# A change to a kernel

A Trainium2 kernel in raw Bass. Each change is traced through the code before it is run; then its result is given, and at the end why.

## The inputs

From the reference program:

~~~python
kernel_name = 'mk_seq_preln_d1_jaxref_r8_7d34bc'
_drawn_inputs = setup_inputs
def setup_inputs(seed: int=0):
    np.random.seed(seed)
    _w = jnp.asarray
    def _L0_attn_setup():
        import jax, jax.numpy as jnp
        import numpy as np
        key = jax.random.key(seed)
        k1, k2, k3 = jax.random.split(key, 3)
        N, S, D = (8, 256, 128)
        x = jax.random.normal(k1, (N, S, D), dtype=jnp.float32)
        std = np.sqrt(2.0 / D).astype(np.float32)
        w_lhs = jax.random.normal(k2, (1, 1, D), dtype=jnp.float32) * std
        w_rhs = jax.random.normal(k3, (1, 1, D), dtype=jnp.float32) * std
        return {'x': x, 'w_lhs': w_lhs, 'w_rhs': w_rhs}
    _L0_attn_in = _L0_attn_setup()
    def _L0_ffn_setup():
        import math
        import jax, jax.numpy as jnp
        import numpy as np
        TOP_K = 2
        _GELU_C = math.sqrt(2.0 / math.pi)
        def gelu_new(x):
            return 0.5 * x * (1.0 + jnp.tanh(_GELU_C * (x + 0.044715 * x * x * x)))
        key = jax.random.key(seed)
        ks = jax.random.split(key, 6)
        B, T, C, E, H = (2, 256, 128, 8, 512)
        s_in = 1.0 / math.sqrt(C)
        s_hid = 1.0 / math.sqrt(H)
        return {'x': jax.random.normal(ks[0], (B, T, C), dtype=jnp.float32), 'router_w': jax.random.normal(ks[1], (E, C), dtype=jnp.float32) * s_in, 'w_fc': jax.random.normal(ks[2], (E, C, H), dtype=jnp.float32) * s_in, 'b_fc': jax.random.normal(ks[3], (E, H), dtype=jnp.float32) * 0.02, 'w_proj': jax.random.normal(ks[4], (E, H, C), dtype=jnp.float32) * s_hid, 'b_proj': jax.random.normal(ks[5], (E, C), dtype=jnp.float32) * 0.02}
    _L0_ffn_in = _L0_ffn_setup()
    _d = {'L0_attn_x': _L0_attn_in['x'], 'L0_attn_w_lhs': _L0_attn_in['w_lhs'], 'L0_attn_w_rhs': _L0_attn_in['w_rhs'], 'L0_ffn_router_w': _L0_ffn_in['router_w'], 'L0_ffn_w_fc': _L0_ffn_in['w_fc'], 'L0_ffn_b_fc': _L0_ffn_in['b_fc'], 'L0_ffn_w_proj': _L0_ffn_in['w_proj'], 'L0_ffn_b_proj': _L0_ffn_in['b_proj']}
    _x0 = _d['L0_attn_x']
    _d['L0_attn_x'] = jax.random.normal(jax.random.fold_in(jax.random.key(seed), 1), (4, 1024, 128), dtype=_x0.dtype)
    del _x0
    return _d
def setup_inputs(seed=0):
    import zlib
    import numpy as np
    out = dict(_drawn_inputs(seed))
    spreads = {}
    factors = {'L0_ffn_b_fc': 6.116, 'L0_ffn_b_proj': 4.093}
    for name, (base, spread) in spreads.items():
        noise = np.random.default_rng([zlib.crc32(name.encode()), seed]).standard_normal(out[name].shape)
        drawn = base * np.exp(spread * noise) if base else spread * noise
        out[name] = jnp.asarray(drawn.astype(out[name].dtype))
    for name, factor in factors.items():
        out[name] = (out[name] * factor).astype(out[name].dtype)
    return out
~~~

## The kernel

This version passes the check below. Parts that the changes do not touch are left out, as marked.

~~~python
import math
from contextlib import ExitStack
import concourse.bass as bass
from concourse import mybir
P = 128
F32 = mybir.dt.float32
F32R = mybir.dt.float32r
F16 = mybir.dt.float16
U32 = mybir.dt.uint32
I32 = mybir.dt.int32
ALU = mybir.AluOpType
ACT = mybir.ActivationFunctionType
# ... lines 13 to 17 left out
def preln_attention_moe(nc, x, w_lhs, w_rhs, router_wT, w_fc, b_fc, w_proj, b_proj, out):
    NT = x.shape[1]
    D = x.shape[2]
    E = router_wT.shape[1]
    HID = w_fc.shape[2]
    HC = HID // P
    B = 4
    BT = NT // B
    S = BT * P
    N = NT * P
    K = 2
    ROW = D + 4
    NUMBER, FIRST_EXPERT, GATES = D, D + 1, D + 2
    H = 2
    W = H * P
    NB = 8
    FULL = 3 * NB
    NTILES = FULL + (K * N + E * (P - 1)) // P - H * FULL
    TURNS = -(-NTILES // NB)
    NTABLE = TURNS * NB
    for n in (2, 3, 4):
        assert (K * n * S - E * (W - 1)) // W >= (n - 1) * NB
    GROUPS = [slice(0, NB), slice(NB, 2 * NB), slice(2 * NB, FULL), slice(FULL, NTABLE)]
    ORDER = list(range(FULL - 4))
# ... lines 42 to 46 left out
    assert sorted(ORDER) == list(range(NTILES))
    NH = 4
    NR = 2 * NB
# ... lines 50 to 53 left out
    with ExitStack() as ctx:
# ... lines 55 to 58 left out
        TU = BT // 2
# ... lines 60 to 109 left out
        slots_in = sb("slots_in", [P, NB * H * ROW], F32)
# ... lines 111 to 138 left out
        before = sb("before", [P, P], F16)
# ... lines 140 to 158 left out
        digit = sb("digit", [P, NB], F32)
        digits = sb("digits", [P, TURNS, NB], F32)
        turn_number = sb("turn_number", [P, TURNS], F32)
        turn_experts = sb("turn_experts", [P, TURNS], I32)
# ... lines 163 to 168 left out
        xs_all = slots_in[:, :].rearrange("p (a h r) -> p a h r", a=NB, h=H)
        xs = [xs_all[:, a, :, :] for a in range(NB)]
# ... lines 171 to 176 left out
        row_gate = sb("row_gate", [P, NB, H], F32)
        gate_parts = sb("gate_parts", [P, NB, K, H], F32)
        chosen_row = sb("chosen_row", [P, NB, H], F32)
        bank = [ctx.enter_context(nc.psum_tensor(f"bank{i}", [P, 512], F32)) for i in range(2)]
# ... lines 181 to 199 left out
        wpr_in = sem("wpr_in")
# ... lines 201 to 231 left out
        again_shifted = sem("again_shifted")
# ... lines 233 to 267 left out
        table_made = sem("table_made")
        xs_in = [sem(f"xs_in{a}") for a in range(NB)]
        xT_made = sem("xT_made")
        first_turned = sem("first_turned")
        stepped = sem("stepped")
# ... lines 273 to 289 left out
        EXPS = 2 * BT
# ... lines 291 to 321 left out
        def exp_at(b, n):
            return EXPS * b + n + 1
# ... lines 324 to 332 left out
        def make_table(eng, link, settle, group):
            of = GROUPS[group]
            last_group = group + 1 == len(GROUPS)
# ... lines 336 to 354 left out
            if group == 0:
# ... lines 356 to 375 left out
            if not last_group:
                settle()
                link(eng.tensor_scalar(capped[:, :, :], per_expert[:, 1:3, :], float(NB), None, ALU.min))
                yield
            settle()
            if group:
# ... lines 382 to 390 left out
            link(eng.tensor_tensor(chosen[:, of, :, :], past[:, of, :].unsqueeze(2).to_broadcast([P, n, 2, E]),
                                   per_expert[:, 0:2, :].unsqueeze(1).to_broadcast([P, n, 2, E]), ALU.mult))
            yield
            settle()
            link(eng.tensor_reduce(sums[:, of, :], chosen[:, of, :, :], AX_X, ALU.add))
            yield
            settle()
            link(eng.tensor_scalar(e_, e_, float(E - 1), None, ALU.min))
            yield
            settle()
            link(eng.scalar_tensor_tensor(out=row, in0=sums[:, of, 1], scalar=float(-w), in1=at, op0=ALU.mult, op1=ALU.add))
            yield
            settle()
            link(eng.tensor_tensor(last, row, sums[:, of, 0], ALU.min))
            yield
            settle()
            link(eng.tensor_tensor(skipped[:, of], row, last, ALU.subtract))
            yield
            settle()
            link(eng.tensor_tensor(spare_row[:, of, 0:h], skipped[:, of].unsqueeze(2).to_broadcast([P, n, h]),
                                   (small_place if last_group else place)[:, :].unsqueeze(1).to_broadcast([P, n, h]), ALU.is_gt))
            yield
            settle()
            link(eng.tensor_tensor(spare_row[:, of, 0:h], spare_row[:, of, 0:h], spare[:, of, 0:h], ALU.mult))
            yield
            settle()
            turns = slice(of.start // NB, of.stop // NB)
            link(eng.tensor_tensor(digits[:, turns, :], e_.rearrange("p (i a) -> p i a", a=NB),
                                   digit[:, :].unsqueeze(1).to_broadcast([P, n // NB, NB]), ALU.mult))
            yield
            settle()
            link(eng.tensor_reduce(turn_number[:, turns], digits[:, turns, :], AX_X, ALU.add))
            yield
            settle()
            link(eng.tensor_copy(turn_experts[:, turns], turn_number[:, turns]))
            yield
            settle()
            if group == 0:
                link(eng.tensor_tensor(used[:, :], capped[:, 1, :], capped[:, 0, :], ALU.subtract))
                yield
                settle()
            elif not last_group:
                link(eng.tensor_tensor(used[:, :], used[:, :], capped[:, 1, :], ALU.add))
                yield
                settle()
                link(eng.tensor_tensor(used[:, :], used[:, :], capped[:, 0, :], ALU.subtract))
                yield
                settle()
            eng.scalar_tensor_tensor(out=tile_start[:, of], in0=e_, scalar=float(N), in1=last, op0=ALU.mult, op1=ALU.add).then_inc(table_made, 1)
        def halves_of(k):
            return H if ORDER[k] < FULL else 1
        def returned_by(k):
            return 16 * sum(halves_of(j) for j in range(k % NR, k, NR))
        def run_each_tile(load_experts, step, lag, between):
            opened = set()
            for k in range(NTILES):
                turn = ORDER[k] // NB
                if turn not in opened:
                    if 0 < turn < len(GROUPS):
                        between(turn)
                    load_experts(turn)
                    opened.add(turn)
                step(k, k % NB)
            for k in range(NTILES, NTILES + lag):
                step(k, k % NB)
        DIGIT = E.bit_length() - 1
        def no_experts(turn):
# ... lines 458 to 464 stand in the diff
            return (digits[turn] >> (DIGIT * place)) & (E - 1)
        def up_ps(k, c):
            return sc_ps[:, 2 * (k % 2) + c // 2, (c % 2) * W:(c % 2) * W + halves_of(k) * P]
        def tile_there(k):
            return 0 <= k < NTILES
# ... lines 470 to 476 stand in the diff
        @block.sync
        def _(sp):
            sp.dma_start(res[:, 0:TU, :], x[:, 0:TU, :]).then_inc(x0_in, 16)
            sp.dma_start(res[:, TU:BT, :], x[:, TU:BT, :]).then_inc(x_in[0], 16)
            sp.dma_start(w_d[:, 0:1], w_lhs).then_inc(w_in, 16)
            sp.dma_start(w_d[:, 1:2], w_rhs).then_inc(w_in, 16)
            sp.dma_start(rwT[:, :], router_wT).then_inc(rw_in, 16)
            for b in range(1, B):
                sp.dma_start(res[:, b * BT:(b + 1) * BT, :], x[:, b * BT:(b + 1) * BT, :]).then_inc(x_in[b], 16)
            sp.dma_start(bfc[:, :, :], b_fc).then_inc(small_in, 16)
            sp.dma_start(bpr[:, :, :], b_proj.unsqueeze(0).to_broadcast([P, E, D])).then_inc(small_in, 16)
            sp.dma_start(raw_fc[:, :], w_fc.rearrange("c e h -> c (e h)")).then_inc(wfc_in, 16)
            sp.dma_start(raw_proj[:, :], w_proj.rearrange("p e c d -> p (e c d)")).then_inc(wpr_in, 16)
            sp.wait_ge(emptied, 32)
            for a in range(2):
                sp.wait_ge(dispatched[a], 16 * K * BT)
            sp.wait_ge(table_made, 1)
            def more_dispatched(group):
                if group < 3:
                    sp.wait_ge(dispatched[group - 1], 16 * K * 2 * BT)
                sp.wait_ge(table_made, group + 1)
            def load(k, a):
                rows = halves_of(k) * P
                start = sp.value_load(tile_start[0:1, ORDER[k]:ORDER[k] + 1], min_val=0, max_val=E * N - rows)
                if k >= NB:
                    if k < NB + 3:
                        sp.wait_ge(stepped, turned_at(k - NB))
                    sp.wait_ge(row_made, k - NB + 2)
                sp.dma_start(xs[a][:, 0:halves_of(k), :],
                             slots[bass.ds(start, rows), :].rearrange("(p h) r -> p h r", h=halves_of(k))).then_inc(xs_in[a], 16)
            run_each_tile(no_experts, load, 0, more_dispatched)
            for a in range(NR):
                sp.wait_ge(returned[a], 16 * sum(halves_of(k) for k in range(a, NTILES, NR)))
            both = results[0:K * N, :].rearrange("(p t k) d -> p t (k d)", p=P, k=K)
            for u in range(2 * B):
                half = (raw_fc, raw_proj)[u // 4][:, :].rearrange("p (t x) -> p t x", x=K * D)
                sp.dma_start(half[:, (u % 4) * TU:(u % 4 + 1) * TU, :], both[:, u * TU:(u + 1) * TU, :]).then_inc(results_in[u], 16)
            for u in range(2 * B):
                sp.wait_ge(added, u + 1)
                sp.dma_start(out[:, u * TU:(u + 1) * TU, :], res[:, u * TU:(u + 1) * TU, :]).then_inc(stored, 16)
            sp.wait_ge(stored, 16 * 2 * B)
        @block.gpsimd
        def _(pool):
            for m in (ident, ident16):
                pool.memset(m[:, :], 0.0).then_inc(consts, 1)
            pool.memset(minus_half[:, :], -0.5).then_inc(consts, 1)
            pool.memset(euler[:, :], math.e).then_inc(consts, 1)
            pool.iota(expert_id[:, :, :], pattern=[[0, BT], [1, E]], base=0, channel_multiplier=0,
                      allow_small_or_imprecise_dtypes=True).then_inc(consts, 1)
            pool.iota(region[:, :], pattern=[[N, E]], base=0, channel_multiplier=0,
                      allow_small_or_imprecise_dtypes=True).then_inc(consts, 1)
            pool.iota(next_slot[:, :], pattern=[[N, E]], base=0, channel_multiplier=0,
                      allow_small_or_imprecise_dtypes=True).then_inc(consts, 1)
            pool.iota(row_id[:, :], pattern=[[K, NT]], base=0, channel_multiplier=K * NT,
                      allow_small_or_imprecise_dtypes=True).then_inc(consts, 1)
            for of in GROUPS:
                pool.iota(tile_id[:, of], pattern=[[1, of.stop - of.start]], base=0, channel_multiplier=0,
                          allow_small_or_imprecise_dtypes=True).then_inc(consts, 1)
                pool.iota(tile_at[:, of], pattern=[[P if of.start == FULL else W, of.stop - of.start]], base=0, channel_multiplier=0,
                          allow_small_or_imprecise_dtypes=True).then_inc(consts, 1)
            for zeros in ends:
                pool.memset(zeros[:, 0:E], 0.0).then_inc(consts, 1)
            for a in range(NB):
                ins = pool.memset(digit[:, a:a + 1], float(E ** a))
            ins.then_inc(consts, 1)
            pool.iota(place[:, :], pattern=[[1, H]], base=0, channel_multiplier=H,
# ... lines 543 to 700 left out
            def step(k, a):
                for i in LAST_SCATTERS.get(k, ()):
                    dispatch(B - 1, i)
                if k >= 4:
                    if k < NTILES - 6:
                        pool.wait_ge(stepped, up_at(k))
                    give_back(k - 4, (k - 4) % NR)
            run_each_tile(no_experts, step, 4, lambda group: None)
        @block.scalar
        def _(act):
            def normalise(u, t):
                act.wait_ge(shift_made, u + 1)
                b = u // 2
                if b >= 2:
                    act.wait_ge(av_done, attended_at(EXPS * (b - 1) - 1))
# ... lines 716 to 730 left out
            def exponent(b, n):
                m = EXPS * b + n
                if n < SHIFTS:
                    act.wait_ge(shifted, shifted_at(b, n))
                else:
                    act.wait_ge(again_shifted, TU * b + n - SHIFTS + 1)
# ... lines 737 to 743 left out
                if u >= 1:
                    act.wait_ge(h2lo_made, u)
                scale = rstd2[:, b % 2, (u % 2) * TU + t:(u % 2) * TU + t + 1]
                bias = shift2[:, u % 2, t:t + 1]
                act.activation(h2[:, t, :], res[:, n, :], ACT.Identity, bias=bias, scale=scale).then_inc(h2_made, 1)
            def high_h2(u):
                act.wait_ge(h2_made, TU * (u + 1))
                b = u // 2
                if b >= 2:
                    act.wait_ge(dispatched[b % 2], 16 * K * BT * (b // 2))
                high = stage[:, b % 2, (u % 2) * TU:(u % 2 + 1) * TU, :].bitcast(F16)[:, :, 0:D]
                act.activation(high, h2[:, :, :], ACT.Copy).then_inc(h2hi_made, 1)
            def split_weights(i):
                raw, hi, lo = piece(i)
                if i == 0:
                    act.wait_ge(scales_made, 1)
                act.activation(hi, raw, ACT.Copy, scale=scale_up[:, 0:1])
                act.activation(raw, raw, ACT.Copy, scale=scale_up[:, 0:1]).then_inc(w_scaled, 1)
            act.wait_ge(rw_in, 16)
            act.activation(rw_hi, rwT[:, :], ACT.Copy).then_inc(rwhi_made, 1)
            for t in range(TU):
                normalise(0, t)
            act.wait_ge(w_made, 1)
            for u in range(2):
                high_parts(u)
            for b in range(B):
                if b == 1:
                    split_weights(0)
                    split_weights(1)
                keep_again(b, 0)
                if b == 1:
                    split_weights(2)
                keep_again(b, 1)
                if b >= 1:
                    make_h2(2 * b - 2, 0)
                    make_h2(2 * b - 2, 1)
                keep_again(b, 2)
                if b >= 1:
                    make_h2(2 * b - 2, 2)
                keep_again(b, 3)
                if b >= 1:
                    make_h2(2 * b - 2, 3)
                keep_rows(2 * b)
                for n in range(BT):
                    exponent(b, n)
                    if n == 0 and b >= 1:
                        high_h2(2 * b - 2)
                    if n in (1, 2, 3, 4) and b + 1 < B:
                        u, t = divmod(2 * (n - 1), TU)
                        normalise(2 * b + 2 + u, t)
                        normalise(2 * b + 2 + u, t + 1)
                    if n in (3, 5) and b == 1:
                        split_weights((n + 3) // 2)
                    if n in (3, 5, 7) and b == B - 2:
                        split_weights((n + 7) // 2)
                    if n >= BT - 2 and b >= 1:
                        for t in (0, 1) if n == BT - 2 else (2, 3):
                            make_h2(2 * b - 1, t)
                        if n == BT - 1:
                            high_h2(2 * b - 1)
                keep_rows(2 * b + 1)
                for n in range(BT, EXPS):
                    if n == BT + 1 and b + 1 < B:
                        high_parts(2 * b + 2)
                    if n == BT + 5 and b + 1 < B:
                        high_parts(2 * b + 3)
                    exponent(b, n)
# ... lines 811 to 817 stand in the diff
                n = 2 * halves_of(k) * P
                act.activation(xT[:, a % NH, 0:n], bank[a % 2][:, :].bitcast(F16)[:, 0:n], ACT.Copy).then_inc(xT_made, 1)
            def gelu(k, a):
                e = expert_of(digits, k)
                act.wait_ge(stepped, up_at(k))
                if k >= NH:
                    act.wait_ge(*down_done(k - NH))
                for c in range(HC):
                    ins = act.activation(hid[:, a % NH, c, 0:halves_of(k) * P], up_ps(k, c), ACT.Gelu_apprx_tanh,
                                         bias=bfc[:, e, c:c + 1], scale=scale_down[:, 0:1])
                ins.then_inc(gelu_done, 1)
            def step(k, a):
                if tile_there(k + 2):
                    copy_xT(k + 2, (a + 2) % NB)
                if tile_there(k):
                    gelu(k, a)
                if k < 2:
                    make_h2(2 * B - 2, 2 + k)
                    if k == 1:
                        high_h2(2 * B - 2)
                if 2 <= k < 6:
                    make_h2(2 * B - 1, k - 2)
                    if k == 5:
                        high_h2(2 * B - 1)
            act.activation(gelu_ready[:, :], scale_down[:, 0:1], ACT.Gelu_apprx_tanh)
            act.wait_ge(table_made, 1)
            copy_xT(0, 0)
            copy_xT(1, 1)
            for t in range(2):
                make_h2(2 * B - 2, t)
            run_each_tile(expert_loader(act, digits), step, 0, lambda group: act.wait_ge(table_made, group + 1))
        @block.tensor
        def _(pe):
            def stay_busy(n):
                for _ in range(n):
                    pe.matmul(av_ps[:, 1, :], busy[:, 0:P], busy[:, :], start=True, stop=True, skip_group_check=True)
            pe.wait_ge(busy_made, 1)
            stay_busy(20)
            pe.wait_ge(consts, N_CONSTS)
            def turn_h(u):
                b = u // 2
                o = bank[u % 2 if u < 2 else 0]
                for t in range(TU):
                    pe.wait_ge(*normalised(u, t))
                    mm = pe.transpose(o[:, t * P:(t + 1) * P], h_aug[:, b % 2, (u % 2) * TU + t, 0:D], ident[:, :])
                mm.then_inc(h_turned, 1)
            def parts_made(u):
                pe.wait_ge(hThi_made, u + 1)
                pe.wait_ge(qhi_made, u + 1)
                pe.wait_ge(hTlo_made, u + 1)
                pe.wait_ge(qlo_made, u + 1)
            def score(b, n):
                r, c = BLOCKS[n]
                rows = slice(r * P, (r + 1) * P)
                cols = slice(c * HALF, (c + 1) * HALF)
                a = b % 2
                o = block_bank(n)
                pe.matmul(o, q_hi[:, a, rows], hT_hi[:, a, cols], start=True, stop=False, skip_group_check=True)
                pe.matmul(o, q_hi[:, a, rows], hT_lo[:, a, cols], start=False, stop=False, skip_group_check=True)
                mm = pe.matmul(o, q_lo[:, a, rows], hT_hi[:, a, cols], start=False, stop=True, skip_group_check=True)
                if n in SCORED:
                    mm.then_inc(scored, 1)
            def turn_negs(u):
                pe.wait_ge(negs_made, u + 1)
                for t in range(TU):
                    mm = pe.transpose(bank[0][:, t * P:(t + 1) * P], neg_cols[:, t, :], ident[:, :])
                mm.then_inc(neg_turned, 1)
# ... lines 885 to 888 left out
            def attend(b, n, parts=range(TU)):
                m = EXPS * b + n
                if 0 in parts:
                    pe.wait_ge(exp_made, m + 1)
                for t in parts:
                    mm = pe.matmul(att[:, t, 0:AUG], probT[:, m % RING, t * P:(t + 1) * P], h_aug[:, b % 2, exp_rows(n), :],
                                   start=(n % BT == 0 and t % 2 == 0), stop=(n % BT == BT - 1), skip_group_check=True)
                if m % GROUP == GROUP - 1 and TU - 1 in parts:
                    mm.then_inc(av_done, 1)
# ... lines 898 to 924 left out
            for b in range(B):
# ... lines 926 to 932 left out
                else:
                    pe.wait_ge(again_shifted, TU * b)
                    for t in range(TU):
                        attend(b - 1, 12, (t,))
                        route(b, (t,))
                    parts_made(2 * b + 1)
                    for t in range(TU):
                        attend(b - 1, 13, (t,))
# ... lines 941 to 951 left out
                if b >= 1:
                    attend(b - 1, 14)
# ... lines 954 to 960 left out
                if b >= 1:
                    attend(b - 1, 15)
# ... lines 963 to 968 left out
                if b == 0:
                    route(0, range(5, BT))
                pe.wait_ge(rows_made, 2 * b + 1)
                shift_scores(0)
                pe.wait_ge(max_made, maxed_at(b, 8))
                shift_scores(1)
                score(b, 9)
                shift_scores(2)
                pe.wait_ge(exp_made, exp_at(b, 0))
                score(b, 10)
                if b >= 1:
                    pe.wait_ge(res_made, 2 * b)
                    pe.wait_ge(lgpart_made, 2 * b)
                else:
                    pe.wait_ge(hrw_kept, 1)
                attend(b, 0)
                pe.wait_ge(max_made, maxed_at(b, 9))
                shift_scores(3)
                if b == B - 1:
                    pe.wait_ge(exp_made, exp_at(b, 1))
                    rank_round(ROUNDS_BY[b - 1] - 2)
                attend(b, 1)
                pe.wait_ge(exp_made, exp_at(b, 1))
                if b == B - 1:
                    pe.wait_ge(ranks_kept, ROUNDS_BY[b - 1] - 1)
                score(b, 11)
                shift_scores(4)
                pe.wait_ge(exp_made, exp_at(b, 2))
                score(b, 12)
                attend(b, 2)
                pe.wait_ge(max_made, maxed_at(b, 11))
                shift_scores(5)
                attend(b, 3)
                pe.wait_ge(exp_made, exp_at(b, 3))
                score(b, 13)
                shift_scores(6)
                pe.wait_ge(exp_made, exp_at(b, 4))
                score(b, 14)
                attend(b, 4)
                pe.wait_ge(max_made, maxed_at(b, 13))
                shift_scores(7)
                pe.wait_ge(exp_made, exp_at(b, 6))
                score(b, 15)
                pe.wait_ge(exp_made, exp_at(b, 5))
                if b >= 1:
                    rank_round(ROUNDS_BY[b - 1] - 1)
                attend(b, 5)
                attend(b, 6)
                pe.wait_ge(exp_made, exp_at(b, 7))
                turn_negs(2 * b + 1)
                attend(b, 7)
                pe.wait_ge(rows_made, 2 * b + 2)
                shift_scores(8)
                if b >= 1:
                    pe.wait_ge(ranks_kept, ROUNDS_BY[b - 1])
                spread_rows()
                if b + 1 < B:
                    turn_h(2 * b + 2)
                shift_scores(9)
                shift_scores(10)
                shift_scores(11)
                pe.wait_ge(res_made, 2 * b + 1)
                pe.wait_ge(lgpart_made, 2 * b + 1)
                attend(b, 8)
                attend(b, 9)
                attend(b, 10)
                if b + 1 < B:
# ... lines 1036 to 1042 stand in the diff
                pe.wait_ge(xs_in[a], 16 * (k // NB + 1))
                if k >= 2:
                    pe.wait_ge(xT_made, k - 1)
                o = bank[a % 2][:, :].bitcast(F16)
                w = halves_of(k) * P
                for part in range(2):
# ... lines 1049 to 1055 stand in the diff
                pe.wait_ge(xT_made, k + 1)
                if k >= 2:
                    pe.wait_ge(gelu_done, k - 1)
                w = halves_of(k) * P
                for c in range(HC):
                    o = up_ps(k, c)
                    of = slice(c * P, (c + 1) * P)
                    pe.matmul(o, wfc_hi[:, e, of], xT[:, a % NH, 0:w], start=True, stop=False, skip_group_check=True)
                    pe.matmul(o, wfc_hi[:, e, of], xT[:, a % NH, w:2 * w], start=False, stop=False, skip_group_check=True)
                    mm = pe.matmul(o, wfc_lo[:, e, of], xT[:, a % NH, 0:w], start=False, stop=True, skip_group_check=True)
                mm.then_inc(stepped, 1)
            def down(k, a):
                e = expert.pop(k)
                pe.wait_ge(gelu_done, k + 1)
                if k == 0:
                    pe.wait_ge(res_made, 2 * B)
                    pe.wait_ge(lgpart_made, 2 * B)
                if k == 3:
                    pe.wait_ge(ranks_kept, len(ROUNDS))
                if k >= 2:
                    pe.wait_ge(biased_made, k - 1)
                for h in range(halves_of(k)):
                    rows = slice(h * P, (h + 1) * P)
                    o = av_ps[:, a % 2, h * D:(h + 1) * D]
                    for c in range(HC):
                        mm = pe.matmul(o, hid[:, a % NH, c, rows], wpr[:, e, c, :], start=(c == 0 and h == 0), stop=(c == HC - 1), skip_group_check=True)
                if k >= LATE:
                    mm.then_inc(late_down, 1)
# ... lines 1084 to 1102 stand in the diff
                if u < 2:
                    dve.wait_ge((x0_in, x_in[0])[u], 16)
                else:
                    dve.wait_ge(x_in[u // 2], 16)
                for t in range(TU):
                    ins = dve.bn_stats(stats[:, u % 2, t, :], res[:, token_tile(u, t), :])
                ins.then_inc(stats_made, 1)
                dve.wait_ge(stats_made, u + 1)
                if u >= 2:
                    dve.wait_ge(mean_turned, u - 1)
                for t in range(TU):
                    ins = dve.bn_aggr(moments[:, u % 2, t, :], stats[:, u % 2, t, :])
                ins.then_inc(moments_made, 1)
                dve.wait_ge(moments_made, u + 1)
                if u >= 4:
                    dve.wait_ge(rstd_made, u - 3)
                dve.tensor_scalar(var_eps[:, u % 4, :], moments[:, u % 2, :, 1], EPS, None, ALU.add).then_inc(var_made, 1)
            def take_spread(u):
                dve.wait_ge(var_made, u + 1)
                dve.wait_ge(rstd_made, u + 1)
                at = slice((u % 2) * TU, (u % 2 + 1) * TU)
                dve.tensor_tensor(spread[:, (u // 2) % 2, at], var_eps[:, u % 4, :], rstd[:, u % 2, :], ALU.mult).then_inc(spread_made, 1)
            def low_parts(u):
                dve.wait_ge(hThi_made, u + 1)
                dve.wait_ge(qhi_made, u + 1)
                b = u // 2
                cols = slice((u % 2) * HALF, (u % 2 + 1) * HALF)
                src = bank[u % 2 if u < 2 else 0][:, :]
                dve.tensor_tensor(hT_lo[:, b % 2, cols], src, hT_hi[:, b % 2, cols].bitcast(F32), ALU.subtract).then_inc(hTlo_made, 1)
                dve.scalar_tensor_tensor(out=q_lo[:, b % 2, cols], in0=src, scalar=w_d[:, 2:3], in1=q_hi[:, b % 2, cols].bitcast(F32),
                                         op0=ALU.mult, op1=ALU.subtract).then_inc(qlo_made, 1)
            def keep_hrw(b):
                dve.wait_ge(hrw_made, b + 1)
                o = route_bank(b)[:, 0:2 * BT * E].rearrange("p (t j e) -> p t e j", j=2, e=E)
                dve.tensor_reduce(h_aug[:, b % 2, :, D + 1:AUG], o, AX_X, ALU.add).then_inc(hrw_kept, 1)
                dve.wait_ge(hrw_kept, b + 1)
                dve.wait_ge(spread_made, 2 * b + 2)
                if b >= 2:
                    dve.wait_ge(lg_made, 2 * b - 2)
                dve.tensor_tensor(x_logits[:, b % 2, :, :], h_aug[:, b % 2, :, D + 1:AUG], bc(spread[:, b % 2, :], BT), ALU.mult).then_inc(xlogits_made, 1)
            chain = [0]
            def link(ins):
                chain[0] += 1
                ins.then_inc(dve_chain, 1)
                dve.wait_ge(dve_chain, chain[0])
            def find_peaks(i):
                if i == 0:
                    dve.wait_ge(wfc_in, 16)
                dve.tensor_reduce(piece_peak[:, i:i + 1], piece(i)[0], AX_X, ALU.max,
                                  apply_absolute_value=True).then_inc(piece_peaks, 1)
            def join_peaks():
                dve.wait_ge(piece_peaks, PIECES)
                dve.tensor_reduce(peak[:, :], piece_peak[:, :], AX_X, ALU.max).then_inc(peak_made, 1)
            def find_scales():
                dve.wait_ge(peaks_made, 1)
                link(dve.tensor_scalar(peaks[:, :], peaks[:, :], 2.0 ** -90, 2.0 ** 100, ALU.max, ALU.min))
                link(dve.tensor_scalar(pow2[:, :].bitcast(U32), peaks[:, :].bitcast(U32), 0x7F800000, None, ALU.bitwise_and))
                link(dve.reciprocal(scale_up[:, :], pow2[:, :]))
                link(dve.tensor_scalar(scale_up[:, :], scale_up[:, :], TOP, None, ALU.mult))
                dve.sem_inc(scales_made, 1)
                link(dve.tensor_scalar(scale_down[:, :], pow2[:, :], 1.0 / TOP, None, ALU.mult))
            def row_max(b, n):
                r, c = BLOCKS[n]
                if n in SCORED_WITH:
                    dve.wait_ge(shifted, shifted_at(b, SCORED_WITH[n]))
                else:
                    dve.wait_ge(scored, scored_at(b, n))
                dve.tensor_reduce(neg_piece[:, r // TU, r % TU, c:c + 1], block_bank(n), AX_X, ALU.max, negate=True).then_inc(max_made, 1)
            def shift_again(b, r):
                dve.wait_ge(rows_spread, b + 1)
                dve.wait_ge(again_kept, TU * b + r + 1)
                dve.tensor_tensor(again[:, r, :], again[:, r, :], bank[1][:, :], ALU.add).then_inc(again_shifted, 1)
# ... lines 1175 to 1186 left out
            def add_attention(u):
                b, half = divmod(u, 2)
                dve.wait_ge(av_done, attended_at(EXPS * b + (7, 15)[half]))
# ... lines 1190 to 1309 left out
            first_table = make_table(dve, note, settle, 0)
# ... lines 1311 to 1326 left out
            def steps(of, n):
                for _ in range(n):
                    next(of, None)
            for b in range(B):
                for n in range(8):
# ... lines 1332 to 1334 left out
                        take_moments2(2 * b - 2)
                    if b == B - 1 and 1 <= n < 5:
                        steps(early, (1, 2, 2, 2)[n - 1])
                    if b == B - 1 and n == 5:
                        find_gap(ROUNDS_BY[b - 1] - 2)
                join_max(2 * b)
                if b < 2:
                    take_stats((2, 6)[b])
                if b == B - 1:
                    steps(first_table, 7)
                row_max(b, 8)
                if b == 0:
                    keep_hrw(0)
                    take_stats(3)
                if b >= 1:
                    add_attention(2 * b - 1)
                row_max(b, 9)
                if b >= 1:
                    add_logits(2 * b - 1)
                else:
                    find_peaks(0)
                row_max(b, 10)
                if b >= 1:
                    if b == B - 1:
                        keep_ranks(ROUNDS_BY[b - 1] - 2)
                        find_slots(ROUNDS_BY[b - 1] - 2)
                    split_h2(2 * b - 2)
                    take_stats2(2 * b - 1)
                else:
                    find_peaks(1)
                    find_peaks(2)
                row_max(b, 11)
                if b >= 1:
                    take_moments2(2 * b - 1)
                    choose = picks(ROUNDS_BY[b - 1] - 1)
                    steps(choose, 3)
                else:
                    find_peaks(3)
                row_max(b, 12)
                if b >= 1:
                    steps(choose, 5)
                else:
                    find_peaks(4)
                    find_peaks(5)
                row_max(b, 13)
                if b >= 1:
                    steps(choose, 5)
                else:
                    find_peaks(6)
                row_max(b, 14)
                if b == 0:
                    find_peaks(7)
                row_max(b, 15)
                join_max(2 * b + 1)
                if b >= 1:
                    find_gap(ROUNDS_BY[b - 1] - 1)
                    keep_ranks(ROUNDS_BY[b - 1] - 1)
                if b == 0:
                    join_peaks()
                if b + 1 < B:
                    take_spread(2 * b + 2)
                    take_spread(2 * b + 3)
                if b < 2:
                    take_stats((4, 7)[b])
                if b == B - 2:
                    dve.wait_ge(ranks_kept, ROUNDS_BY[1])
                    steps(first_table, 5)
# ... lines 1402 to 1411 stand in the diff
                        split_h2(2 * b - 1)
                    low_parts(2 * b + 2)
                    for r in (2, 3):
                        shift_again(b, r)
                if b == 0:
                    take_stats(5)
                if b + 1 < B:
                    low_parts(2 * b + 3)
                if b == 0:
                    find_scales()
                if b == B - 2:
                    split_h2(2 * b - 1)
                if 1 <= b < B - 1:
                    find_slots(b - 1)
                if b + 1 < B:
                    add_logits(2 * b)
                    if b == B - 2:
                        early = picks(ROUNDS_BY[b] - 2)
                        steps(early, 6)
                    row_max(b + 1, 0)
                    take_stats2(2 * b)
                    keep_hrw(b + 1)
                if b == B - 1:
                    split_h2(2 * b - 1)
                    take_stats2(2 * b)
                    take_moments2(2 * b)
                    add_logits(2 * b)
            dve.wait_ge(table_made, 1)
            second_table = make_table(dve, note, settle, 1)
            steps(second_table, 8)
            add_attention(2 * B - 1)
            add_logits(2 * B - 1)
            late_table = make_table(dve, note, settle, 2)
            small_table = make_table(dve, note, settle, 3)
            last = len(ROUNDS) - 1
            choose = picks(last)
            digits = {}
            def keep_rows(k, a):
                dve.wait_ge(xs_in[a], 16 * (k // NB + 1))
                if k >= NB:
                    dve.wait_ge(gated_made, k - NB + 1)
                if k >= NR:
                    dve.wait_ge(returned[k % NR], returned_by(k))
                n, at = halves_of(k), ORDER[k]
                e, slot_rows = of_expert[:, at:at + 1], xs[a][:, 0:n, :]
                first_expert = slot_rows[:, :, FIRST_EXPERT]
                dve.scalar_tensor_tensor(out=gate_parts[:, a, 0, 0:n], in0=first_expert, scalar=e, in1=slot_rows[:, :, GATES],
                                         op0=ALU.is_equal, op1=ALU.mult)
                dve.scalar_tensor_tensor(out=gate_parts[:, a, 1, 0:n], in0=first_expert, scalar=e, in1=slot_rows[:, :, GATES + 1],
                                         op0=ALU.not_equal, op1=ALU.mult)
                dve.scalar_tensor_tensor(out=chosen_row[:, a, 0:n], in0=first_expert, scalar=e, in1=slot_rows[:, :, NUMBER],
                                         op0=ALU.not_equal, op1=ALU.add).then_inc(row_parts, 1)
                dve.wait_ge(row_parts, k + 1)
                dve.tensor_tensor(row_gate[:, a, 0:n], gate_parts[:, a, 0, 0:n], gate_parts[:, a, 1, 0:n], ALU.add)
                dve.tensor_tensor(result_row[k % NR][:, 0:n], chosen_row[:, a, 0:n], spare_row[:, at, 0:n], ALU.max).then_inc(row_made, 1)
            def add_bias(k, a):
                e, n = expert_of(digits, k), halves_of(k)
                dve.wait_ge(*down_done(k))
                o = av_ps[:, a % 2, 0:n * D].rearrange("p (h d) -> p h d", h=n)
                y = biased[:, a % NH, 0:n, :]
                dve.tensor_tensor(y, o, bpr[:, bass.ds(e, 1), :].to_broadcast([P, n, D]), ALU.add).then_inc(biased_made, 1)
            def gate(k, a):
                dve.wait_ge(biased_made, k + 1)
                if k >= NR:
                    dve.wait_ge(returned[k % NR], returned_by(k))
                for h in range(halves_of(k)):
                    ins = dve.tensor_scalar(gated[k % NR][h], biased[:, a % NH, h, :], row_gate[:, a, h:h + 1], None, ALU.mult)
                ins.then_inc(gated_made, 1)
            def step(k, a):
# ... lines 1481 to 1483 left out
                if 1 <= k < 4:
                    steps(choose, (5, 5, 3)[k - 1])
# ... lines 1486 to 1488 left out
                if k < 5:
                    steps(second_table, (3, 4, 4, 2, 20)[k])
# ... lines 1491 to 1495 left out
                if 8 <= k < 12:
                    steps(late_table, (8, 8, 8, 20)[k - 8])
                if 12 <= k < 16:
                    steps(small_table, (8, 8, 8, 20)[k - 12])
                if tile_there(k):
                    keep_rows(k, a)
                if k >= 3:
                    add_bias(k - 3, (a - 3) % NB)
                    gate(k - 3, (a - 3) % NB)
            run_each_tile(expert_loader(dve, digits), step, 3, lambda group: dve.wait_ge(table_made, group + 1))
# ... lines 1506 to 1544 left out
~~~

## The check

Each version is built for the chip and then run in the instruction-level simulator with its race detector on. The run must end, and the outputs must be finite and agree with the reference within bounds. A version can fail by a data race, a semaphore race, a deadlock, NaN or inf, wrong values, a read of memory that it has not written, or a refusal by the build. The simulator fills memory that was never written with NaN and refuses most reads of bytes that still belong to an earlier tile.

## Change 1, to the kernel above

~~~diff
--- before.py
+++ after.py
@@ -458,7 +458,8 @@
             pass
         def expert_loader(engine, digits):
             def load_experts(turn):
-                digits[turn] = engine.value_load(turn_experts[0:1, turn:turn + 1], min_val=0, max_val=E ** NB - 1)
+                if turn not in digits:
+                    digits[turn] = engine.value_load(turn_experts[0:1, turn:turn + 1], min_val=0, max_val=E ** NB - 1)
             return load_experts
         def expert_of(digits, k):
             turn, place = divmod(ORDER[k], NB)
@@ -470,7 +471,7 @@
         def up_at(k):
             return k + 1
         def turned_at(k):
-            return max(k - 1, 1)
+            return max(k - 1, 1 if k < 2 else 2)
         LATE = NTILES - 5
         def down_done(k):
             return (late_down, k - LATE + 1) if k >= LATE else (stepped, k + 4)
@@ -811,7 +812,7 @@
             act.wait_ge(small_in, 32)
             digits = {}
             def copy_xT(k, a):
-                if k < 2:
+                if k < 3:
                     act.wait_ge(first_turned, k + 1)
                 else:
                     act.wait_ge(stepped, turned_at(k))
@@ -1036,7 +1037,7 @@
                     parts_made(2 * b + 2)
                     turn_h(2 * b + 3)
                 attend(b, 11)
-            for n in range(12, EXPS):
+            for n in (12, 13):
                 attend(B - 1, n)
             digits, expert = {}, {}
             def turn_slots(k, a):
@@ -1049,7 +1050,7 @@
                     for h in range(halves_of(k)):
                         x = xs[a][:, h, :].bitcast(F16)[:, part * D:(part + 1) * D]
                         mm = pe.transpose(o[:, part * w + h * P:part * w + (h + 1) * P], x, ident16[:, :])
-                if k < 2:
+                if k < 3:
                     mm.then_inc(first_turned, 1)
             def up(k, a):
                 e = expert[k] = expert_of(digits, k)
@@ -1084,19 +1085,25 @@
             def step(k, a):
                 if tile_there(k + 2):
                     turn_slots(k + 2, (a + 2) % NB)
-                if tile_there(k):
+                if 0 < k < NTILES:
                     up(k, a)
                 if k >= 2:
                     down(k - 2, (a - 2) % NB)
                 if k == 4:
                     pe.wait_ge(biased_made, 2)
                     rank_round(len(ROUNDS) - 1)
+            load_experts = expert_loader(pe, digits)
             pe.wait_ge(w_split, PIECES)
-            pe.wait_ge(wpr_in, 16)
             pe.wait_ge(table_made, 1)
+            pe.wait_ge(again_shifted, TU * B)
             turn_slots(0, 0)
             turn_slots(1, 1)
-            run_each_tile(expert_loader(pe, digits), step, 2, lambda group: pe.wait_ge(table_made, group + 1))
+            attend(B - 1, 14)
+            load_experts(0)
+            up(0, 0)
+            attend(B - 1, 15)
+            pe.wait_ge(wpr_in, 16)
+            run_each_tile(load_experts, step, 2, lambda group: pe.wait_ge(table_made, group + 1))
         @block.vector
         def _(dve):
             def take_stats(u):
@@ -1402,10 +1409,11 @@
                 if b == B - 1:
                     steps(first_table, 8)
                 add_attention(2 * b)
+                if b == B - 1:
+                    steps(first_table, 20)
                 for r in range(TU) if b == B - 1 else (0, 1):
                     shift_again(b, r)
                 if b == B - 1:
-                    steps(first_table, 20)
                     find_slots(ROUNDS_BY[b - 1] - 1)
                 if b + 1 < B:
                     if b == 1:
~~~

### Trace

1. Hunks in diff order.
 - `load_experts`: the `value_load` is skipped when `turn in digits`. Shared by ACT, PE and DVE.
 - `turned_at`: the value for k=2 goes from 1 to 2. Affects SP's `stepped` wait.
 - ACT `copy_xT`: k=2 now waits on `first_turned` instead of `stepped`.
 - PE: attends 14 and 15 of the last batch leave the loop; `att`, `probT`, `h_aug`, `av_done`.
 - PE `turn_slots`: k=2 also increments `first_turned`.
 - PE `step` and prologue: `up(0,0)` moves ahead of step 0, between attends 14 and 15; new wait `again_shifted, TU * B`; `wpr_in` wait moves down; `bank[0..1]`, `sc_ps`.
 - DVE: the end of `first_table` runs before the last batch's `shift_again`; `table_made`, `again_shifted`.

2. Constants. The input is 4x1024x128, so N=4096, NT=32, BT=8, TU=4, EXPS=16, E=8, NB=8, FULL=24. NTILES = 24 + (8192+1016)//128 - 48 = 24+71-48 = 47; TURNS=6, LATE=42. `ORDER[k]=k` for k<20.

3. `load_experts`. PE calls it for turn 0, then `run_each_tile` finds turn 0 unopened and calls it again; the guard returns with the same register. `up(0,0)` comes after the first call, so `digits[0]` exists when `expert_of` reads it. ACT and DVE begin with their own empty dictionaries, so their loads are unchanged. `wait_ge(table_made, 1)` precedes PE's load, and `turn_experts` of group 0 was written and settled before the increment of `table_made`. Closed.

4. `stepped` counts. Only `up` is seen to increment it, because `down` increments `late_down` or leaves completion to a later `up`. PE's order is now T0, T1, attend 14, U0 (stepped 1), attend 15, T2, T3, U1 (2), T4, U2 (3), D0, T5, U3 (4), D1.
 - `up_at(0)=1` and `up_at(1)=2` hold.
 - `down_done(0)=(stepped,4)`: U3 follows D0. Holds.
 - `turned_at(0)=turned_at(1)=1`: U0 follows T0 and T1.
 - `turned_at(2)=2`: U1 follows T2. The old value 1 would have been too early.
 - `turned_at(3)=2`: U1 follows T3. `turned_at(4)=3`: U2 follows T4.
 At the end, step 46 issues U46, and steps 47 and 48 fail `0 < k < NTILES` just as they failed `tile_there`. The Trainium skill's TensorE page says matmuls start and complete in program order, so a later `up` covers earlier transposes.

5. Does `copy_xT(2)` wait for the right transpose? It waits for `first_turned` 3. T0, T1 and T2 give 1, 2, 3, all from PE in order, so no other increment can meet the wait. `copy_xT(3)` takes `stepped` 2, after T3.

6. Is there a cycle at the start of the tiles? U0 needs `xT_made` 1; ACT's `copy_xT(0)` needs `small_in`, `table_made` 1 and `first_turned` 1. T0 needs `xs_in[0]`, which SP issues after `table_made` and the dispatches of batches 0 and 1. None of the visible producers needs attends 14 or 15 of batch 3. `copy_xT(1)` needs T1, also before attend 14. Then ACT step 0 waits for T2; PE reaches T2 after U0, attend 15 and `wpr_in`, needing `xT_made` 1 only. U1 needs `xT_made` 2. T4 and U2 need `xT_made` 3, and U2 also needs `gelu_done` 1; gelu(0) needs U0. D0 needs `res_made` 8, from DVE's `add_attention(7)`, which waits for attend 15. This chain progresses.

7. Can ACT's exponents 14 and 15 block on the delayed attends? PE now waits for `again_shifted` 16 before attend 14; those increments are DVE's `shift_again(3, 0..3)`, waiting on `rows_spread` 4 and `again_kept` 16. Both are made before the tail of PE and the last exponents of ACT. Total is TU*B = 4*4 = 16, correct. The ring wait inside `exponent` is left out; attends through 13 are issued before the pause, and the old order already required that exponent 15 not wait for attend 15. An even GROUP leaves no `av_done` increment at attend 14. GROUP itself is not printed, but the waits at n=7 and 15 suit an even value.

8. PSUM `bank[0]` and `bank[1]`. T1 writes `bank[1]`, which `shift_again` reads on DVE. Formerly attend 15's `exp_made` wait implied those reads; T1 now precedes it. The new wait for `again_shifted` 16 stands before T0 and T1, and the increments sit on the reading instructions. For `bank[0]`, the last printed user is `turn_negs(7)`; PE has already waited for `rows_made` 8 before `shift_scores(8)`. T2 waits for `xT_made` 1 and T3 for 2, so a bank is copied before reuse. Closed.

9. `sc_ps`. U0 writes banks 0 and 1 of `sc_ps`. The exponents that read scores there are among 0..11; exponents 12..15 follow `again_shifted` and use the shifted copies. U0 follows attend 14's wait for `exp_made` 63, so the score readers are done. U0 also needs `copy_xT(0)`, issued after exponent 15 on ACT. U1, into banks 2 and 3, follows attend 15. No collision.

10. Attention accumulator. Attends 14 and 15 use `start=False` (14%8 and 15%8 are nonzero). The `first_mm` flags of U0 and of the transposes clear bits only in their own banks, by the Trainium skill's PSUM page. U0 writes `sc_ps` and T0/T1 write `bank`, so the `att` sums keep their bits. D0, which writes `av_ps`, still waits for `res_made` 8 and `lgpart_made` 8.

11. SBUF overlap. `copy_xT(0)`, `copy_xT(1)` and gelu(0) may now run beside attends 14 and 15, which read `probT` and `h_aug`. Whether `xT` or `hid` shares bytes with those is in left-out lines; nothing printed shows it. gelu(1) needs `stepped` 2, after attend 15. `xT` slot 0 is rewritten by `copy_xT(4)` behind `stepped` 3, after U0.

12. DVE move. Is the table's input changed by `shift_again`? That writes only `again`. `find_slots` still follows both pieces. The generator's notes and settles keep their own sequence. `table_made` may come earlier, so SP may fill `xs` earlier; those bytes are `slots_in`. A sharing of `slots_in` with `again` would already have raced with ACT's exponents in the passing order, since SP never waited for them.

13. SP reuse. k=8 and 9 wait for `stepped` 1, k=10 for 2, each after its transpose. k=11 relies on `row_made` 5; `keep_rows(4)` follows DVE's `add_bias(0)` behind `stepped` 4, hence T3 is done.

14. Weights. U0 needs `wfc_hi` and `wfc_lo`, covered by `w_split`, whose wait stays first. `wpr` is read first in D0, step 2, after the moved `wpr_in` wait. The producer of the last `w_split` count is left out; ACT scales its pieces by batch B-2.

15. Weighing. No fault appears in the printed lines. The riskiest new access is T1 into `bank[1]` ahead of the last attends, closed by `pe.wait_ge(again_shifted, TU * B)`; the next is the shifted `stepped` count, closed by `first_turned` 3 and `turned_at(2)=2`. What remains is unseen aliasing or an unseen gpsimd dependency. The forecast is a pass.

Verdict before the run: it passes the check (chance of passing: 83 in 100).

### Result

The version passed the check. It also gave the right result on a Trainium2 chip.

## Why change 1 passed

A near version failed with a data race:

~~~text
PsumBankConflict: PSUM bank conflict (core 0): Activation READ(bank0) and the earlier PE WRITE(bank0) both use PSUM bank 0, partitions 0-31, and nothing orders them: the earlier instruction is PE instruction #708 and engine Activation is only synchronized with PE instructions through #700.
Prior Instruction I-4950 :  PE Matmult out=[dt.float16@bank0_set+384:[[1024, 128], [1, 128]]] in=[dt.float16@ident16_set:[[128, 128], [1, 128]], dt.float16@slots_in_set+1448:[[4224, 128], [1, 128]]] start_tensor_calc=True stop_tensor_calc=True is_transpose=True tile_size=(128, 128) tile_position=(0, 0) 
[cut]
~~~

From that version to this one:

~~~diff
--- before.py
+++ after.py
@@ -472,5 +472,5 @@
             return k + 1
         def turned_at(k):
-            return max(k - 1, 1)
+            return max(k - 1, 1 if k < 2 else 2)
         LATE = NTILES - 5
         def down_done(k):
@@ -813,5 +813,5 @@
             digits = {}
             def copy_xT(k, a):
-                if k < 2:
+                if k < 3:
                     act.wait_ge(first_turned, k + 1)
                 else:
@@ -1051,5 +1051,5 @@
                         x = xs[a][:, h, :].bitcast(F16)[:, part * D:(part + 1) * D]
                         mm = pe.transpose(o[:, part * w + h * P:part * w + (h + 1) * P], x, ident16[:, :])
-                if k < 2:
+                if k < 3:
                     mm.then_inc(first_turned, 1)
             def up(k, a):
~~~

The easiest break is `copy_xT(2)`. The change moves `up(0, 0)` before `turn_slots(2)`, so `stepped` reaches 1 before T2 is issued. PE order is T0, T1, attend 14, U0, attend 15, T2, T3, U1.

In the near version ACT takes the `else` branch for k=2 and waits for `stepped` 1, since `turned_at(2)` is `max(1, 1)`. That proves U0 and the PE work before it, not T2.

The message names the pair. Its `slots_in_set+1448` is 2·528 + 264 + 128, so a=2, h=1, part 1. Its `bank0_set+384` is 256 + 128. This is the last transpose of T2. The four matmuls of attend 15 and the four transposes of T2 after #700 give #708, so #700 is likely U0's last matmul. The ACT read is likely `copy_xT(2)`.

Here `if k < 3` stands on both sides: T2 makes `first_turned` 3, and ACT waits for 3.

`turned_at(2)` is now 2, which serves SP's load 10 into `xs[2]`. With 1, `stepped` would not cover T2; in the printed lines `row_made` 4, from `keep_rows(3)`, does not cover T2 either. The near version had 1 here too, but its message names only the PSUM conflict, so this part was not shown by a run.

The rule, from the code and the message, is that a reader's count must be reached at or after its producer. That the later `up` covers earlier transposes rests on the TensorE page: matmuls complete in program order.

The trace in hindsight. The forecast was right. Step 4 decided it with "The old value 1 would have been too early", and step 5 closed the ACT side with `first_turned` 3; the near run confirms the ACT side of that hazard, and its message says nothing of SP's load.

Step 11 is false in part: "gelu(0) may now run beside attends 14 and 15". gelu(0) waits for `stepped` 1, which U0 gives after attend 14, and it stands on ACT behind `copy_xT(2)`, whose `first_turned` 3 T2 gives after attend 15, so neither attend can overlap it.

Steps 7, 9, 11, 12 and 14 lean on left-out lines: the ring wait, which exponents read `sc_ps`, SBUF sharing, the exponents' reads, and the producer of `w_split`. The pass shows no conflict there in the simulator; the chip run gave the right result.

To carry over. When an instruction that increments a progress semaphore is moved ahead of other work on its queue, recount every wait on that semaphore at the first indices, and check that each count still follows the access it stood for.
